# A change to a kernel

A Trainium2 kernel in raw Bass. Each change is traced through the code before it is run; then its result is given, and at the end why.

## The kernel

This version passes the check below. Parts that the changes do not touch are left out, as marked.

~~~python
import concourse.bass as bass
from concourse import mybir
from contextlib import ExitStack
ALU = mybir.AluOpType
ACT = mybir.ActivationFunctionType
AX = mybir.AxisListType
F32 = mybir.dt.float32
I32 = mybir.dt.int32
U32 = mybir.dt.uint32
P = 128
LN_EPS = 1e-5
TINY = 1e-12
ROW_BITS = 7
NODE_BITS = 13
PAD_NODE = (1 << NODE_BITS) - 1
KEY_BASE = 0x20000000
def make_plan(levels):
    plan = []
    for k in range(1, ROW_BITS + 1):
        plan += [("plain", "A", k, j) for j in range(k - 1, -1, -1)]
    for k in range(ROW_BITS + 1, levels + 1):
        plan.append(("enter", "B", k, k - 1))
        plan += [("plain", "B", k, j) for j in range(k - 2, ROW_BITS - 1, -1)]
        plan.append(("enter", "A", k, ROW_BITS - 1))
        plan += [("plain", "A", k, j) for j in range(ROW_BITS - 2, -1, -1)]
    return plan
def inner(x, w, part):
    v = x[:, part[0]:part[1], :].rearrange("p t (g b l) -> p (t g) b l", b=2, l=w)
    return v[:, :, 0, :], v[:, :, 1, :]
def directed(x, w, a, d, part):
    v = x[:, part[0]:part[1], :].rearrange("p t (g d a b l) -> p (t g) d a b l", d=2, a=a, b=2, l=w)
    return v[:, :, d, :, 0, :], v[:, :, d, :, 1, :]
def outer(x, u, nb):
    n = nb // (2 * u) * (2 * u)
    pairs = []
    if n:
        v = x[:, 0:n, :].rearrange("p (q b u) m -> p q b (u m)", b=2, u=u)
        pairs.append((v[:, :, 0, :], v[:, :, 1, :]))
    left = nb - n - u
    if left > 0:
        pairs.append((x[:, n:n + left, :], x[:, n + u:nb, :]))
        return pairs, (n + left, n + u)
    return pairs, (n, nb)
# ... lines 44 to 58 left out
        def pick(x, d):
            v = x[:, 0:12, :].rearrange("p (q d b) m -> p q d b m", d=2, b=2)
            return v[:, :, d, 0, :], v[:, :, d, 1, :]
# ... lines 62 to 68 left out
def run(eng, n, unroll, head, body):
    end = head + (n - head) // unroll * unroll
    for i in range(head):
        body(i, i % unroll)
    if end > head:
        with eng.Fori(0, (end - head) // unroll) as turn:
            for u in range(unroll):
                body(turn * unroll + (head + u), (head + u) % unroll)
    for i in range(end, n):
        body(i, i % unroll)
def after(eng, sem, i, lag, per=1):
    if isinstance(i, int) and i < lag:
        return
    eng.wait_ge(sem, (i - lag + 1) * per)
def bcast(ap, axis, n):
    v = ap.unsqueeze(axis)
    shape = list(v.shape)
    shape[axis] = n
    return v.broadcast_to(shape)
def gps_layer(nc, x, src, dst, W, Wl, Wr, gnn_b, w_qkv, mem_kv, w_out, b_out, g_out, g_pre,
              router_w, w1, b1, w2, b2, out):
    N, D = x.shape
    E = src.shape[0]
    HD, C = Wl.shape
    _, MH, MD, MEM = mem_kv.shape
    HID = MH * MD
    NE, _, F = w1.shape
    T = -(-N // P)
    TAIL = N - (T - 1) * P
    SCALE = float(MD) ** -0.5
    KC = D // P
    TS = 7
    NS = T // TS
    PARTS = ((0, 2), (2, 5), (5, 7))
    SLOTS = [(2 * TS * P * (b - a) + NE * (P - 1)) // P for a, b in PARTS]
    SLOT0 = [sum(SLOTS[:p]) for p in range(len(PARTS))]
    NSLOT = sum(SLOTS)
    assert T == TS * NS and HID == P and D == HD * C and F == D
    BLK = P * P
    NB = -(-E // BLK)
    LEVELS = (NB * BLK - 1).bit_length()
    assert NB == 13 and LEVELS == 18 and N <= PAD_NODE
    FULL = (NB - 1) * BLK
    ROWS = (E - FULL) // P
    REST = E - FULL - ROWS * P
    HALVES = ((0, 8), (8, NB))
    GT = 2
    GE = GT * P
    RING = 8
    HOTS = 8
    NG = (E + T * (GE - 1)) // GE
    GW = C + HD
    RW = D + HD
    GC = -(-NG // P)
# ... lines 123 to 125 left out
    table_d = nc.dram_tensor("gather_table", (T * P, GW), F32).ap()
    sorted_d = nc.dram_tensor("sorted_edges", (NB * BLK * 2,), F32).ap()
    groups_d = nc.dram_tensor("group_table", (2, P * GC), I32).ap()
    bases_d = nc.dram_tensor("group_bases", (P * GC,), F32).ap()
    slots_d = [nc.dram_tensor(f"slot_rows{p}", (n * P, D), F32).ap() for p, n in enumerate(SLOTS)]
    expert_d = [nc.dram_tensor(f"expert_rows{p}", (n * P, D), F32).ap() for p, n in enumerate(SLOTS)]
    with ExitStack() as ctx:
        def sb(name, shape, dt=F32):
            return ctx.enter_context(nc.sbuf_tensor(name, shape, dt))
        def sem(name):
            return ctx.enter_context(nc.semaphore(name))
        ps = ctx.enter_context(nc.psum_tensor("ps", [P, 8, 512], F32))
        ident = sb("ident", [P, P])
        ones = sb("ones", [P, P])
        lane = sb("lane", [P, P])
        lane_i = sb("lane_i", [P, P], I32)
        row_i = sb("row_i", [P, 1], I32)
        rowf = sb("rowf", [P, 1])
        sign7 = sb("sign7", [P, 1])
        eps_t = sb("eps_t", [P, 1])
        base = sb("base", [P, T, D])
        mv = sb("mv", [P, T, 2])
        rstd = sb("rstd", [P, T])
        rstd1 = sb("rstd1", [P, T])
        nmr = sb("nmr", [P, T])
        rsc = sb("rsc", [P, T])
        tmpT = sb("tmpT", [P, T])
        el_all = sb("el_all", [P, T, HD + 1])
        big = sb("big", [P, T * RW])
        kv = big[:, 0:T * 2 * HID].rearrange("p (t c) -> p t c", t=T)
        att = big[:, 0:T * D].rearrange("p (t c) -> p t c", t=T)
        acc = big[:, :].rearrange("p (t c) -> p t c", t=T)
        n_sort = NB * P
        A_Q, A_TB = 0, T * HID
        A_E = A_TB + T * GW
        A_K = A_E + 2 * n_sort
        A_END1 = A_K + 3 * n_sort
        A_W1, A_W2 = 0, NE * KC * F
        A_B = A_W2 + NE * KC * D
        A_F = A_B + 2 * NE * D
        A_END2 = max(A_F + TS * D + 18 * D, A_END1 + P * GC)
        A_G = A_K
        arena = sb("arena", [P, max(A_END1, A_END2)])
        q_all = arena[:, A_Q:A_TB].rearrange("p (t c) -> p t c", t=T)
        tb = arena[:, A_TB:A_E].rearrange("p (t c) -> p t c", t=T)
        src_i = arena[:, A_E:A_E + n_sort].bitcast(I32).rearrange("p (t l) -> p t l", t=NB)
# ... lines 172 to 178 left out
        b2_b = arena[:, A_B + NE * D:A_F].rearrange("p (e f) -> p e f", e=NE)
        low = arena[:, A_F:A_F + TS * D].rearrange("p (t c) -> p t c", t=TS)
        def pages(first, n):
            return [arena[:, A_F + (TS + first + i) * D:A_F + (TS + first + i + 1) * D] for i in range(n)]
        slot_y, hidT, slot_o, tokT = pages(0, 4), pages(4, 2), pages(6, 3), pages(9, 3)
        back = [arena[:, A_F + i * 2 * D:A_F + (i + 1) * 2 * D].rearrange("p (c d) -> p c d", c=2) for i in range(3)]
# ... lines 185 to 192 left out
        assert P * GC <= A_END2 - A_END1 and A_G + GT * (RING * GW + (HOTS + 2) * P + 2 * RW) <= A_END1
        wcat = sb("wcat", [P, KC, GW + HD + 3 * HID])
        CQ = GW + HD
        wlr = sb("wlr", [2 * HD, C])
        wlrT = sb("wlrT", [C, 2 * HD])
        gpre_t = sb("gpre_t", [P, KC])
        wout_s = sb("wout_s", [P, D])
        rows_b = sb("rows_b", [P, 2, D])
        gnnb_t = sb("gnnb_t", [P, C])
        mk_t = sb("mk_t", [P, 2, MEM])
        rw_s = sb("rw_s", [NE, D])
# ... lines 204 to 226 left out
        DLAG, PLAG = 5, 1
        trow = sb("trow", [3, P * GC + RING], I32)
        kd = [sb(f"kd{i}", [P, GT, 2]) for i in range(RING)]
        def ring(start, n, width):
            return [arena[:, start + i * GT * width:start + (i + 1) * GT * width].rearrange("p (c w) -> p c w", c=GT) for i in range(n)]
# ... lines 232 to 273 left out
        s_base = sem("s_base")
# ... lines 275 to 305 left out
        s_pd = sem("s_pd")
# ... lines 307 to 309 left out
        s_fill = sem("s_fill")
        s_eexp = sem("s_eexp")
        s_sd = sem("s_sd")
        s_y = sem("s_y")
# ... lines 314 to 320 left out
        s_sy = [sem(f"s_sy{i}") for i in range(len(slot_y))]
        s_sTp = sem("s_sTp")
        s_sT = sem("s_sT")
        s_h = sem("s_h")
# ... lines 325 to 335 left out
        at = {}
        def sl(i, n=1):
            return slice(i, i + n) if isinstance(i, int) else bass.ds(i, n)
        NW = 14
        FIRST = 1
        assert RING * GE <= FIRST * BLK
        EARLY = 30
        LATE = [(EARLY, 39), (39, T)]
        COUNTS = [0, 0, 13, 8, 12, 16]
        assert sum(COUNTS) == T
        CTX = [(0, 21), (21, T)]
        ROWS_AT = 6
        CHUNKS = [(0, 11), (11, 24), (24, 38), (38, T)]
        assert (LEVELS - ROW_BITS) == ROWS_AT + len(CHUNKS) + 1
        pd = [0]
        seen = {}
        def part_of(j):
            return max(p for p in range(len(PARTS)) if SLOT0[p] <= j)
        def stores_before(q, j):
            return 16 * len(range(q, j, len(slot_o)))
        LATE_ST = NS - 1
        AT = {"elu": 0, "x2": 1, "stats": 2, "sd": 3, "rstd": 4, "max": 5, "y": 5, "lexp": 6, "turn": 6, "top": 7, "copy": 7, "logits": 8,
              "add": 9, "max6": 16, "lexp6": 17, "top6": 18, "rank": 20, "slots": 21}
        MERGE = {}
        for t in range(PARTS[0][0] * TS, PARTS[0][1] * TS):
            MERGE[SLOT0[1] + 10 + 2 * t] = t
        for t in range(PARTS[1][0] * TS, PARTS[1][1] * TS):
            MERGE[SLOT0[2] + 9 + (t - PARTS[1][0] * TS) * 5 // 4] = t
        LAG = 4
        assert max(MERGE) < NSLOT + LAG and len(MERGE) == PARTS[1][1] * TS and NS == 7
        def merged_by(s):
            return [t for q, t in MERGE.items() if q == s - 3 and t % TS == TS - 1]
        def gathered(g, u):
            return (g - u) * (16 * GT // RING) + 16 * GT
        def loaded(g, u):
            return (g - u) * (16 // RING) + 16
        def blocks_of(eng, row, g):
            return nc.values_load_multi_w_load_instructions(
                trow[row:row + 1, sl(g, RING)], engines=[eng.engine], min_val=0, max_val=T - 1,
                skip_runtime_bounds_check_because="DVE clamps the block to T - 1 where it works the table out, and the rest of the row is zero")[1]
        def experts_of(eng, j):
            return nc.values_load_multi_w_load_instructions(
                expert[0:1, j:j + 8], engines=[eng.engine], min_val=0, max_val=NE - 1,
                skip_runtime_bounds_check_because="DVE clamps the expert to NE - 1 where it works the table out, and the rest of the row is zero")[1]
        @block.vector
        def _(dve):
            n = [0]
            def step(ins, name=None):
                ins.then_inc(s_step, 1)
                n[0] += 1
                if name:
                    at[name] = n[0]
                dve.wait_ge(s_step, n[0])
# ... lines 389 to 395 left out
            step(dve.tensor_scalar(sign7[:, :], sign7[:, :], 2.0, -1.0, ALU.mult, ALU.add))
            step(dve.memset(el_all[:, :, HD:HD + 1], 1e30), "const")
            dve.wait_ge(s_once, 1)
            small = ps[:, 4, :]
            dve.tensor_copy(wT[:, :, :], small[0:C, 0:KC * P].rearrange("p (k n) -> p k n", k=KC))
            dve.tensor_copy(wlrT[:, :], small[0:C, KC * P:KC * P + 2 * HD])
            o = KC * P + 2 * HD
            dve.tensor_copy(rwT[:, :, :], small[:, o:o + KC * NE].rearrange("p (k e) -> p k e", k=KC))
            o += KC * NE
            step(dve.tensor_copy(gpre_t[:, :], small[:, o:o + KC]), "small")
            for k in range(KC):
                step(dve.tensor_scalar(wcat[:, k, CQ:], wcat[:, k, CQ:], gpre_t[:, k:k + 1], None, ALU.mult))
            dve.wait_ge(s_once, 2)
            step(dve.tensor_copy(wcat[:, :, C:CQ], ps[:, 5, 0:KC * 2 * HD].rearrange("p (k h) -> p k h", k=KC)), "wcat")
            dve.wait_ge(s_xl, 16 * 5)
            for t in range(T):
                ins = dve.bn_stats(stats[:, t, :], base[:, t, :])
            step(ins)
            for t in range(T):
                ins = dve.bn_aggr(mv[:, t, :], stats[:, t, :])
            step(ins, "mv")
            dve.wait_ge(s_aonce, 1)
            step(dve.reciprocal(rstd[:, :], tmpT[:, :]))
            step(dve.scalar_tensor_tensor(out=nmr[:, :], in0=mv[:, :, 0], scalar=-1.0, in1=rstd[:, :], op0=ALU.mult, op1=ALU.mult), "nmr")
            step(dve.tensor_scalar(rstd1[:, :], rstd[:, :], 1.0, None, ALU.add))
            step(dve.tensor_tensor(tmpT[:, :], mv[:, :, 1], rstd[:, :], ALU.mult))
            step(dve.tensor_tensor(tmpT[:, :], tmpT[:, :], rstd[:, :], ALU.mult), "norm2")
            dve.wait_ge(s_aonce, 2)
            step(dve.tensor_scalar(tmpT[:, :], tmpT[:, :], TINY, None, ALU.max))
            step(dve.reciprocal(rsc[:, :], tmpT[:, :]))
            step(dve.tensor_scalar(rsc[:, :], rsc[:, :], float(D) ** 0.5, None, ALU.mult), "rsc")
            q4 = q_all[:, :, :].rearrange("p t (h d) -> p (t h) d", h=MH)
            def attention(level, place):
                piece = (level, place)
                if piece == (2, 0):
                    dve.wait_ge(s_kv, T)
                    step(dve.tensor_reduce(kmaxp[:, :], kv[:, 0:T - 1, 0:HID].rearrange("p t c -> p c t"), AX.X, ALU.max))
                    step(dve.tensor_tensor(kmaxp[0:TAIL, :], kmaxp[0:TAIL, :], kv[0:TAIL, T - 1, 0:HID], ALU.max), "kmaxp")
                if piece == (2, 1):
                    dve.wait_ge(s_once, 3)
                    step(dve.tensor_reduce(kmx[:, 0:1], ps[:, 4, 0:P], AX.X, ALU.max))
                    step(dve.tensor_reduce(kmx[:, 1:2], mk_t[:, 0, :], AX.X, ALU.max))
                    step(dve.tensor_tensor(kmx[:, 0:1], kmx[:, 0:1], kmx[:, 1:2], ALU.max))
                    step(dve.tensor_scalar(kmx[:, 2:3], kmx[:, 0:1], -1.0, None, ALU.mult), "nkmx")
                    dve.wait_ge(s_base, T)
                    step(dve.tensor_scalar(kdiag[:, :], ident[:, :], kmx[:, 0:1], None, ALU.mult), "kdiag")
                if piece == (2, 2):
                    dve.wait_ge(s_once, 4)
                    step(dve.tensor_copy(kmaxb[:, :], ps[:, 5, 0:P]), "kmaxb")
                if piece == (2, 3):
                    step(dve.tensor_reduce(qst[:, 0, :], q4, AX.X, ALU.max), "qmax")
                if piece == (3, 0):
                    dve.wait_ge(s_once, 5)
# ... lines 449 to 500 left out
            for kind, side, k, j in plan:
# ... lines 502 to 508 left out
                if kind == "plain" and j >= 2 * ROW_BITS:
                    dve.wait_ge(s_key, m)
                    reads, lone = outer(a, 1 << (j - 2 * ROW_BITS), NB)
                    for (al, ah), (bl, bh) in zip(reads, outer(b, 1 << (j - 2 * ROW_BITS), NB)[0]):
                        dve.tensor_tensor(bl, al, ah, ALU.min).then_inc(s_key, 1)
                        dve.tensor_tensor(bh, al, ah, ALU.max).then_inc(s_key, 1)
                        m += 2
                    dve.tensor_copy(b[:, lone[0]:lone[1], :], a[:, lone[0]:lone[1], :]).then_inc(s_key, 1)
                    m += 1
                    done = [m, m]
                elif kind == "plain":
                    w = 1 << (j if side == "A" else j - ROW_BITS)
                    for h, part in enumerate(HALVES):
# ... lines 522 to 526 left out
                        for (al, ah), (bl, bh), up in views:
                            dve.tensor_tensor(bl, al, ah, ALU.min if up else ALU.max).then_inc(s_key, 1)
                            dve.tensor_tensor(bh, al, ah, ALU.max if up else ALU.min).then_inc(s_key, 1)
                            m += 2
                        done[h] = m
# ... lines 532 to 568 left out
            def logit(g, u, part):
# ... lines 570 to 572 left out
                if part == 0:
                    dve.wait_ge(s_el, g + 1)
                    dve.wait_ge(s_gat[u], gathered(g, u))
                    dve.tensor_tensor(zz[0], pz[:, :, 0:HD], gat[u][:, :, C:GW], ALU.add).then_inc(s_z, 1)
                if part == 1:
                    dve.wait_ge(s_z, g * 3 + 1)
                    dve.scalar_tensor_tensor(out=zz[1], in0=zz[0], scalar=0.2, in1=zz[0], op0=ALU.mult, op1=ALU.max).then_inc(s_z, 1)
                if part == 2:
                    dve.wait_ge(s_z, g * 3 + 2)
                    dve.tensor_tensor(zz[2], pz[:, :, HD:HD + 1].broadcast_to([P, GT, HD]), zz[1], ALU.min).then_inc(s_z, 1)
            def one_hot(g, u):
                dve.wait_ge(s_loc, g + 1)
                after(dve, s_agg, g, HOTS)
                dve.tensor_tensor(hot[u % HOTS][:, :, :], bcast(plane, 1, GT), bcast(loc[u % 2][:, :], 2, P), ALU.is_equal).then_inc(s_hot, 1)
            def weigh(g, u):
                par = u % 2
                dve.wait_ge(s_e, g + 1)
                e4 = bcast(pw, 3, C)
                x4 = bcast(gat[u][:, :, 0:C], 2, HD)
                dve.tensor_tensor(wx[par][:, :, 0:D].rearrange("p c (h d) -> p c h d", h=HD), x4, e4, ALU.mult).then_inc(s_wx, 1)
            def add_up(g, par, b):
                dve.wait_ge(s_agg, g + 1)
                if isinstance(g, int) and g == 0:
                    dve.wait_ge(s_zero, 2)
                after(dve, s_acc, g, 1)
                dve.tensor_tensor(acc[:, bass.ds(b, 1), :], ps[:, 4 + par:5 + par, 0:RW], acc[:, bass.ds(b, 1), :], ALU.add).then_inc(s_acc, 1)
            def group(g, u):
                now = g if isinstance(g, int) else NG // 2
                thinks = 2 <= now < NG + 2
                if u == 0:
                    home[0] = blocks_of(dve, 1, g)
                if thinks:
                    logit(g - 2, (u - 2) % RING, 0)
                if now < NG:
                    one_hot(g, u)
                if thinks:
                    logit(g - 2, (u - 2) % RING, 1)
                if 5 <= now < NG + 5:
                    add_up(g - 5, (u - 5) % 2, home[0][u])
                if thinks:
                    logit(g - 2, (u - 2) % RING, 2)
                if 3 <= now < NG + 3:
                    weigh(g - 3, (u - 3) % RING)
            run(dve, NG, RING, RING, group)
            for g in range(NG, NG + 5):
                group(g, g % RING)
            dve.wait_ge(s_acc, NG)
            def did(ins, name=None):
                ins.then_inc(s_pd, 1)
                pd[0] += 1
                if name:
                    seen[name] = pd[0]
                dve.wait_ge(s_pd, pd[0])
            dn = [den[:, k_, :].rearrange("p (t h) -> p t h", t=TS) for k_ in range(2)]
            def tiles(st):
                return slice(st * TS, st * TS + TS)
            def average(st):
                rows = acc[:, tiles(st), :]
                heads = rows[:, :, 0:D].rearrange("p t (h d) -> p t h d", h=HD)
                did(dve.tensor_scalar(dn[0], rows[:, :, D:RW], TINY, None, ALU.max))
                did(dve.reciprocal(dn[1], dn[0]))
                did(dve.tensor_tensor(heads, heads, bcast(dn[1], 3, C), ALU.mult))
                did(dve.tensor_tensor(heads, heads, bcast(bcast(gnnb_t[:, :], 1, HD), 1, TS), ALU.add))
                did(dve.tensor_scalar(low, rows[:, :, 0:D], 0.0, None, ALU.min), ("neg", st))
            def elu(st):
                rows = acc[:, tiles(st), 0:D]
                dve.wait_ge(s_eexp, st + 1)
                did(dve.scalar_tensor_tensor(out=rows, in0=rows, scalar=0.0, in1=low, op0=ALU.max, op1=ALU.add), ("elu", st))
            def residual(st):
                x2 = base[:, tiles(st), :]
                did(dve.scalar_tensor_tensor(out=x2, in0=acc[:, tiles(st), 0:D], scalar=-1.0, in1=x2, op0=ALU.add, op1=ALU.add))
            def moments(st):
                for t in range(TS):
                    ins = dve.bn_stats(st2[:, t, :], base[:, st * TS + t, :])
                did(ins)
                for t in range(TS):
                    ins = dve.bn_aggr(mv2[:, st * TS + t, :], st2[:, t, :])
                did(ins, ("mv", st))
            def scales(st):
                r = tiles(st)
                dve.wait_ge(s_sd, st + 1)
                did(dve.reciprocal(ln2[:, 1, r], ln2[:, 0, r]))
                did(dve.tensor_scalar(ln2[:, 3, r], ln2[:, 1, r], 1.0, None, ALU.add))
                did(dve.scalar_tensor_tensor(out=ln2[:, 2, r], in0=mv2[:, r, 0], scalar=-1.0, in1=ln2[:, 1, r], op0=ALU.mult, op1=ALU.mult), ("nmr", st))
            r3 = [rt[:, k_, :].rearrange("p (t e) -> p t e", t=TS) for k_ in range(3)]
            logits = ps[:, 7, 0:TS * NE].rearrange("p (t e) -> p t e", t=TS)
            def most(st):
                dve.wait_ge(s_lg, (st + 1) * TS)
                did(dve.tensor_reduce(rs[:, 0, :], logits, AX.X, ALU.max))
                did(dve.tensor_tensor(r3[0], logits, bcast(rs[:, 0, :], 2, NE), ALU.subtract), ("lsub", st))
            def best(st, part=None):
                r = tiles(st)
                if part != 1:
                    dve.wait_ge(s_lexp, st + 1)
                    did(dve.tensor_reduce(rs[:, 1, :], r3[1], AX.X, ALU.add))
                    did(dve.reciprocal(rs[:, 2, :], rs[:, 1, :]))
                    did(dve.tensor_tensor(r3[2], r3[1], bcast(rs[:, 2, :], 2, NE), ALU.mult))
                    for t in range(TS):
                        ins = dve.max(top[:, t, :], r3[2][:, t, :])
                    did(ins)
                    for t in range(TS):
                        ins = dve.max_index(topi[:, t, :], top[:, t, :], r3[2][:, t, :])
                    did(ins)
                if part != 0:
                    did(dve.tensor_copy(topf[:, :, 0:2], topi[:, :, 0:2]))
                    did(dve.tensor_tensor(rs[:, 3, :], top[:, :, 0], top[:, :, 1], ALU.add))
                    did(dve.tensor_scalar(rs[:, 3, :], rs[:, 3, :], TINY, None, ALU.max))
                    did(dve.reciprocal(rs[:, 0, :], rs[:, 3, :]))
                    did(dve.tensor_tensor(share[:, r, :], top[:, :, 0:2], bcast(rs[:, 0, :], 2, 2), ALU.mult))
                    for c in range(2):
                        did(dve.tensor_tensor(chosen[:, c, r, :], bcast(lane[:, 0:NE], 1, TS), topf[:, :, c:c + 1].broadcast_to([P, TS, NE]), ALU.is_equal))
                    did(dve.tensor_tensor(taken[:, r, :], chosen[:, 0, r, :], chosen[:, 1, r, :], ALU.add), ("taken", st))
            def ranks(p):
# ... lines 686 to 734 left out
            def add_b1(j, e):
                dve.wait_ge(s_h, j + 1)
                if j >= 2:
                    dve.wait_ge(s_gTp, j - 1)
                dve.tensor_tensor(hid[j % 2][:, :].unsqueeze(1), ps[:, 1 + j % 2:2 + j % 2, 0:D], b1_b[:, bass.ds(e, 1), :], ALU.add).then_inc(s_hb, 1)
            def add_b2(j, e):
                r = j % len(slot_o)
                dve.wait_ge(s_o, j + 1)
                if j >= len(slot_o):
                    dve.wait_ge(s_so[r], 16 * (j // len(slot_o)))
                dve.tensor_tensor(slot_o[r].unsqueeze(1), ps[:, 4 + j % 2:5 + j % 2, 0:D], b2_b[:, bass.ds(e, 1), :], ALU.add).then_inc(s_ob, 1)
            def merge(t):
                r = t % len(back)
                row = base[:, t, :]
                dve.wait_ge(s_yadd, t // TS + 1)
                dve.wait_ge(s_back[r], 32 * (t // len(back) + 1))
                did(dve.scalar_tensor_tensor(out=row, in0=back[r][:, 0, :], scalar=share[:, t, 0:1], in1=row, op0=ALU.mult, op1=ALU.add))
                dve.scalar_tensor_tensor(out=row, in0=back[r][:, 1, :], scalar=share[:, t, 1:2], in1=row, op0=ALU.mult, op1=ALU.add).then_inc(s_comb, 1)
            named = {}
            L = LATE_ST
# ... lines 755 to 789 left out
        def _(pe):
# ... lines 791 to 807 left out
            def turn_x(i, u):
                pe.wait_ge(s_xn, i + 1)
                after(pe, s_xT, i, 2)
                for k in range(KC):
                    ins = pe.transpose(ps[:, 4 + u, k * P:k * P + P], xn[u][:, k * P:k * P + P], ident[:, :])
                ins.then_inc(s_xTp, 1)
            def project(i, u):
                pe.wait_ge(s_xT, i + 1)
                after(pe, s_kv, i, 2)
                for k in range(KC):
                    ins = pe.matmul(ps[:, 6 + u, 0:CQ + 3 * HID], xnT[u][:, k, :], wcat[:, k, :], start=(k == 0), stop=(k == KC - 1))
                ins.then_inc(s_proj, 1)
            def tile(i, u):
                turn_x(i, u)
                if not (isinstance(i, int) and i == 0):
                    project(i - 1, 1 - u)
            run(pe, EARLY, 2, 4, tile)
            def turn_q(t):
                if t >= 2:
                    pe.wait_ge(s_qT, t - 1)
                pe.transpose(ps[:, 6 + t % 2, 0:P], q_all[:, t, :], ident[:, :]).then_inc(s_qTp, 1)
            def mix(t):
                pe.wait_ge(s_qT, t + 1)
                if t >= 2:
                    pe.wait_ge(s_arow, t - 1)
                pe.matmul(ps[:, 4 + t % 2, 0:D], qT[t % 2], mixw[:, :], start=True, stop=False)
                pe.matmul(ps[:, 4 + t % 2, 0:D], ones[0:1, :], rows_b[0:1, 0, :], start=False, stop=True).then_inc(s_mixp, 1)
# ... lines 835 to 885 left out
            def turn_hot(g, u):
                par = u % 2
                pe.wait_ge(s_hot, g + 1)
                after(pe, s_hT, g, 2)
                for c in range(GT):
                    ins = pe.transpose(ps[:, par, c * P:c * P + P], hot[u % HOTS][:, c, :], ident[:, :])
                ins.then_inc(s_hTp, 1)
            def aggregate(g, u):
                par = u % 2
                pe.wait_ge(s_wx, g + 1)
                after(pe, s_acc, g, 2)
                for c in range(GT):
                    ins = pe.matmul(ps[:, 4 + par, 0:RW], hot[u % HOTS][:, c, :], wx[par][:, c, :], start=(c == 0), stop=(c == GT - 1))
                ins.then_inc(s_agg, 1)
            home = [None]
            def spread_el(g, u, b):
                par = u % 2
                pe.wait_ge(s_hT, g + 1)
                after(pe, s_z, g, 2, 3)
                for c in range(GT):
                    ins = pe.matmul(ps[:, 2 + par, c * (HD + 1):(c + 1) * (HD + 1)], hotT[par][:, c, :],
                                    el_all[:, bass.ds(b, 1), :].rearrange("p a h -> p (a h)"), start=True, stop=True)
                ins.then_inc(s_el, 1)
            def group(g, u):
                now = g if isinstance(g, int) else NG // 2
                if u == 0:
                    home[0] = blocks_of(pe, 2, g)
                if 4 <= now < NG + 4:
                    aggregate(g - 4, (u - 4) % RING)
                if 1 <= now < NG + 1:
                    spread_el(g - 1, (u - 1) % RING, home[0][u])
                if now < NG:
                    turn_hot(g, u)
# ... lines 919 to 921 left out
            def turn(t):
                pe.wait_ge(s_y, t + 1)
                if t:
                    pe.wait_ge(s_yT, t)
                for k in range(KC):
                    ins = pe.transpose(ps[:, 6, k * P:k * P + P], acc[:, t, k * P:k * P + P], ident[:, :])
                ins.then_inc(s_yTp, 1)
            def route(t):
                pe.wait_ge(s_yT, t + 1)
                st, c = t // TS, t % TS
                if c == 0 and st:
                    pe.wait_ge(s_pd, seen[("lsub", st - 1)])
                    for p in range(len(PARTS)):
                        if ("ranked", p) in seen and PARTS[p][1] <= st:
                            pe.wait_ge(s_pd, seen[("ranked", p)])
                for k in range(KC):
                    ins = pe.matmul(ps[:, 7, c * NE:(c + 1) * NE], tokT[t % len(tokT)][:, k * P:k * P + P], rwT[:, k, :], start=(k == 0), stop=(k == KC - 1))
                ins.then_inc(s_lg, 1)
            def count_up(p):
                pe.wait_ge(s_pd, seen[("taken", PARTS[p][1] - 1)])
                t0, t1 = PARTS[p][0] * TS, PARTS[p][1] * TS
                w_ = (t1 - t0) * NE
                rows = taken[:, t0:t1, :].rearrange("p t e -> p (t e)")
                pe.matmul(ps[:, 7, 0:w_], ltri[:, :], rows, start=True, stop=True)
                pe.matmul(ps[:, 7, 256:256 + w_], ones[:, :], rows, start=True, stop=True).then_inc(s_rank, 1)
            for st in range(NS - 1):
                for p in range(len(PARTS) - 1):
# ... lines 949 to 955 left out
            def turn_slot(j):
                r = j % len(slot_y)
                pe.wait_ge(s_sy[r], 16 * (j // len(slot_y) + 1))
                if j:
                    pe.wait_ge(s_sT, j)
                for k in range(KC):
                    ins = pe.transpose(ps[:, 0, k * P:k * P + P], slot_y[r][:, k * P:k * P + P], ident[:, :])
                ins.then_inc(s_sTp, 1)
            def hidden(j, e):
                pe.wait_ge(s_sT, j + 1)
                if j >= 2:
                    pe.wait_ge(s_hb, j - 1)
                for k in range(KC):
                    ins = pe.matmul(ps[:, 1 + j % 2, 0:F], slot_T[j % 2][:, k, :], w1_s[:, bass.ds(e, 1), k, :].rearrange("p a f -> p (a f)"), start=(k == 0), stop=(k == KC - 1))
                ins.then_inc(s_h, 1)
            def turn_hidden(j):
                pe.wait_ge(s_g, j + 1)
                if j:
                    pe.wait_ge(s_gT, j)
                for k in range(KC):
                    ins = pe.transpose(ps[:, 3, k * P:k * P + P], hid[j % 2][:, k * P:k * P + P], ident[:, :])
                ins.then_inc(s_gTp, 1)
            def outward(j, e):
                pe.wait_ge(s_gT, j + 1)
                if j >= 2:
                    pe.wait_ge(s_ob, j - 1)
                for k in range(KC):
                    ins = pe.matmul(ps[:, 4 + j % 2, 0:D], hidT[j % 2][:, k * P:k * P + P], w2_s[:, bass.ds(e, 1), k, :].rearrange("p a f -> p (a f)"), start=(k == 0), stop=(k == KC - 1))
                ins.then_inc(s_o, 1)
# ... lines 985 to 994 left out
                if s < NSLOT:
                    turn_slot(s)
                if 1 <= s < NSLOT + 1:
                    if (s - 1) % 8 == 0:
                        named.update(zip(range(s - 1, s + 7), experts_of(pe, s - 1)))
                    hidden(s - 1, named[s - 1])
                if 2 <= s < NSLOT + 2:
                    turn_hidden(s - 2)
                if 3 <= s < NSLOT + 3:
                    outward(s - 3, named[s - 3])
        @block.scalar
        def _(act):
            act.wait_ge(s_step, at["mv"])
            act.activation(tmpT[:, :], mv[:, :, 1], ACT.Sqrt, bias=eps_t[:, 0:1]).then_inc(s_aonce, 1)
            act.wait_ge(s_step, at["norm2"])
            act.activation(tmpT[:, :], tmpT[:, :], ACT.Sqrt, scale=float(D)).then_inc(s_aonce, 1)
            act.wait_ge(s_step, at["rsc"])
            def normalise(i, u):
                after(act, s_xTp, i, 2)
                row = base[:, i, :] if isinstance(i, int) else base[:, sl(i), :].rearrange("p a c -> p (a c)")
                act.activation(xn[u][:, :], row, ACT.Identity, bias=nmr[:, sl(i)], scale=rstd[:, sl(i)]).then_inc(s_xn, 1)
                act.activation(row, row, ACT.Identity, bias=nmr[:, sl(i)], scale=rstd1[:, sl(i)]).then_inc(s_base, 1)
            def copy_xT(i, u):
                act.wait_ge(s_xTp, i + 1)
                after(act, s_proj, i, 2)
                act.activation(xnT[u][:, :, :], ps[:, 4 + u, 0:D].rearrange("p (k n) -> p k n", k=KC), ACT.Copy).then_inc(s_xT, 1)
            def store(i, u):
                act.wait_ge(s_proj, i + 1)
                proj = ps[:, 6 + u:7 + u, :]
                act.activation(tb[:, sl(i), :], proj[:, :, 0:GW], ACT.Copy)
                act.activation(el_all[:, sl(i), 0:HD], proj[:, :, GW:CQ], ACT.Copy)
                act.activation(q_all[:, sl(i), :], proj[:, :, CQ:CQ + HID], ACT.Copy, scale=rsc[:, sl(i)])
                act.activation(kv[:, sl(i), :], proj[:, :, CQ + HID:CQ + 3 * HID], ACT.Copy, scale=rsc[:, sl(i)]).then_inc(s_kv, 1)
            def tile(i, u):
                now = i if isinstance(i, int) else T // 2
                if now < T:
                    normalise(i, u)
                if 1 <= now < T + 1:
                    copy_xT(i - 1, 1 - u)
                if 2 <= now:
                    store(i - 2, u)
            run(act, EARLY, 2, 2, tile)
            def count_sources(blocks):
                for b in blocks:
                    if b:
                        act.wait_ge(s_cnt, b)
                    act.activation(junk, src_i, ACT.Sign, bias=nthr[:, b:b + 1], accum_out=cnt[:, b:b + 1]).then_inc(s_cnt, 1)
            def copy_qT(t):
                act.wait_ge(s_qTp, t + 1)
                if t >= 2:
                    act.wait_ge(s_mixp, t - 1)
                act.activation(qT[t % 2], ps[:, 6 + t % 2, 0:P], ACT.Copy).then_inc(s_qT, 1)
            def row(t):
                act.wait_ge(s_mixp, t + 1)
                act.activation(att[:, t, :], ps[:, 4 + t % 2, 0:D], ACT.Copy)
                if t:
                    act.wait_ge(s_arow, t)
                act.activation(sq[:, :], ps[:, 4 + t % 2, 0:D], ACT.Square, accum_out=ss[:, t:t + 1]).then_inc(s_arow, 1)
            def attention(piece):
# ... lines 1054 to 1057 left out
                if piece == 2:
                    act.wait_ge(s_step, at["nkmx"])
                    act.activation(mexp[:, :], mk_t[:, 0, :], ACT.Exp, bias=kmx[:, 2:3]).then_inc(s_aonce, 1)
                if piece == 3:
                    for c in range(NS):
                        act.wait_ge(s_ksub, c + 1)
                        kc = kv[:, TS * c:TS * c + TS, 0:HID]
                        act.activation(kc, kc, ACT.Exp).then_inc(s_kexp, 1)
                if piece == 4:
                    act.wait_ge(s_soft, 1)
                    act.activation(q_all[:, :, :], q_all[:, :, :], ACT.Exp).then_inc(s_aonce, 1)
                if 0 <= piece - ROWS_AT < len(CHUNKS):
                    t0, t1 = CHUNKS[piece - ROWS_AT]
# ... lines 1071 to 1075 left out
                    act.wait_ge(s_arow, t1)
                    act.activation(ss[:, t0:t1], ss[:, t0:t1], ACT.Sqrt, scale=1.0 / D).then_inc(s_aonce, 1)
            act.wait_ge(s_edges, 96)
            turns = 0
# ... lines 1080 to 1096 left out
            for n_, (c0, c1) in enumerate(((0, kept), (kept, T * RW))):
                act.wait_ge(s_scaled, 3 * (len(CHUNKS) - 1 + n_))
                act.activation(big[:, c0:c1], ones[:, 0:1].broadcast_to([P, c1 - c0]), ACT.Copy, scale=0.0).then_inc(s_zero, 1)
            def load_expert(e):
                if e == 0:
                    act.wait_ge(s_tab, 16)
                    act.wait_ge(s_qTp, T)
                act.dma_start(w1_s[:, e, :, :], w1[e].rearrange("(k p) f -> p k f", p=P)).then_inc(s_ew, 16)
                act.dma_start(w2_s[:, e, :, :], w2[e].rearrange("(k p) f -> p k f", p=P)).then_inc(s_ew, 16)
                if e == NE - 1:
                    act.wait_ge(s_srt, 16)
                    for rows, d in ((b1_b, b1), (b2_b, b2)):
                        act.dma_start(rows.rearrange("p e f -> p (e f)"), d.rearrange("e f -> (e f)").partition_broadcast(P)).then_inc(s_ew, 16)
            def weights(g, u):
                par = u % 2
                act.wait_ge(s_z, g * 3 + 3)
                after(act, s_agg, g, 2)
                after(act, s_wx, g, 1)
                z_in = zed[par][:, 2, :].rearrange("p (c h) -> p c h", c=GT)
                act.activation(pw, z_in, ACT.Exp)
                act.activation(wx[par][:, :, D:RW], z_in, ACT.Exp).then_inc(s_e, 1)
            def copy_hot(g, u):
                par = u % 2
                act.wait_ge(s_hTp, g + 1)
                after(act, s_el, g, 2)
                act.activation(hotT[par][:, :, :], ps[:, par, 0:GT * P].rearrange("p (c n) -> p c n", c=GT), ACT.Copy).then_inc(s_hT, 1)
            def locate(g, u):
                act.wait_ge(s_kd[u], loaded(g, u))
                after(act, s_hot, g, 2)
                act.activation(loc[u % 2][:, :], kd[u][:, :, 0], ACT.Identity, bias=bases[:, sl(g)]).then_inc(s_loc, 1)
            def group(g, u):
                now = g if isinstance(g, int) else NG // 2
                if now < NG:
                    locate(g, u)
                if 1 <= now < NG + 1:
                    copy_hot(g - 1, (u - 1) % RING)
                if 3 <= now < NG + 3:
                    weights(g - 3, (u - 3) % RING)
                if isinstance(g, int) and g < NE:
                    load_expert(g)
            assert NE <= RING
            act.wait_ge(s_row, 64)
            run(act, NG, RING, RING, group)
            for g in range(NG, NG + 3):
                group(g, g % RING)
            def exp_low(st):
                act.wait_ge(s_pd, seen[("neg", st)])
                act.activation(low, low, ACT.Exp).then_inc(s_eexp, 1)
            def root(st):
                r = slice(st * TS, st * TS + TS)
                act.wait_ge(s_pd, seen[("mv", st)])
                act.activation(ln2[:, 0, r], mv2[:, r, 1], ACT.Sqrt, bias=eps_t[:, 0:1]).then_inc(s_sd, 1)
            def normal(t):
                act.wait_ge(s_pd, seen[("nmr", t // TS)])
                act.activation(acc[:, t, 0:D], base[:, t, :], ACT.Identity, bias=ln2[:, 2, t:t + 1], scale=ln2[:, 1, t:t + 1]).then_inc(s_y, 1)
            def copy_turned(t):
                act.wait_ge(s_yTp, t + 1)
                if t >= len(tokT):
                    act.wait_ge(s_lg, t - len(tokT) + 1)
                act.activation(tokT[t % len(tokT)], ps[:, 6, 0:D], ACT.Copy).then_inc(s_yT, 1)
            def plus_normal(t):
                if t % TS == 0:
                    act.wait_ge(s_y, t + TS)
                ins = act.activation(base[:, t, :], base[:, t, :], ACT.Identity, bias=ln2[:, 2, t:t + 1], scale=ln2[:, 3, t:t + 1])
                if t % TS == TS - 1:
                    ins.then_inc(s_yadd, 1)
            def exp_logits(st):
                act.wait_ge(s_pd, seen[("lsub", st)])
                act.activation(rt[:, 1, :], rt[:, 0, :], ACT.Exp).then_inc(s_lexp, 1)
            exp_low(0)
            for st in range(NS - 1):
                root(st)
                if st:
# ... lines 1170 to 1177 left out
            def copy_slot(j):
                act.wait_ge(s_sTp, j + 1)
                if j >= 2:
                    act.wait_ge(s_h, j - 1)
                act.activation(slot_T[j % 2].rearrange("p k n -> p (k n)"), ps[:, 0, 0:D], ACT.Copy).then_inc(s_sT, 1)
            def gelu(j):
                act.wait_ge(s_hb, j + 1)
                act.activation(hid[j % 2][:, :], hid[j % 2][:, :], ACT.Gelu).then_inc(s_g, 1)
            def copy_hidden(j):
                act.wait_ge(s_gTp, j + 1)
                if j >= 2:
                    act.wait_ge(s_o, j - 1)
                act.activation(hidT[j % 2], ps[:, 3, 0:D], ACT.Copy).then_inc(s_gT, 1)
            first = LATE_ST * TS
            for s in range(NSLOT + LAG):
# ... lines 1193 to 1196 left out
                if 0 <= s - AT["y"] < 4:
                    for t in range(2 * (s - AT["y"]), min(TS, 2 * (s - AT["y"]) + 2)):
                        normal(first + t)
                if 0 <= s - AT["copy"] < TS:
# ... lines 1201 to 1212 left out
        def _(pool):
            pool.memset(src_i[:, NB - 1, :], PAD_NODE).then_inc(s_pad, 1)
            pool.memset(dst_i[:, NB - 1, :], 0).then_inc(s_pad, 1)
            pool.memset(trow[:, :], 0).then_inc(s_pad, 1)
            pool.memset(base[:, T - 1, :], 0.0).then_inc(s_pad, 1)
            pool.memset(ident[:, :], 0.0).then_inc(s_pad, 1)
            pool.memset(ltri[:, :], 1.0).then_inc(s_pad, 1)
            pool.memset(ones[:, :], 1.0).then_inc(s_const, 1)
            pool.iota(lane_i[:, :], [[1, P]], base=0, channel_multiplier=0).then_inc(s_const, 1)
            pool.iota(row_i[:, :], [[1, 1]], base=0, channel_multiplier=GC).then_inc(s_const, 1)
            pool.wait_ge(s_pad, 6)
            pool.affine_select(out=ltri[:, :], in_=ltri[:, :], compare_op=ALU.is_gt, fill=0.0, base=0,
                               pattern=[[1, P]], channel_multiplier=-1).then_inc(s_const, 1)
            pool.affine_select(out=ident[:, :], in_=ident[:, :], compare_op=ALU.not_equal, fill=1.0, base=0,
                               pattern=[[-1, P]], channel_multiplier=1).then_inc(s_const, 1)
            pool.wait_ge(s_step, at["kmaxb"])
            for c in range(NS):
                kc = kv[:, TS * c:TS * c + TS, 0:HID]
                pool.tensor_tensor(kc, kc, bcast(kmaxb[:, :], 1, TS), ALU.subtract).then_inc(s_ksub, 1)
            q4 = q_all[:, :, :].rearrange("p t (h d) -> p (t h) d", h=MH)
            pool.wait_ge(s_step, at["qmax"])
            pool.tensor_tensor(q4, q4, bcast(qst[:, 0, :], 2, MD), ALU.subtract).then_inc(s_soft, 1)
            pool.wait_ge(s_step, at["qrec"])
            pool.tensor_tensor(q4, q4, bcast(qst[:, 1, :], 2, MD), ALU.mult).then_inc(s_soft, 1)
            for c, (t0, t1) in enumerate(CHUNKS):
                pool.wait_ge(s_step, at[f"scale{c}"])
                rows, n_ = att[:, t0:t1, :], t1 - t0
                pool.tensor_tensor(rows, rows, bcast(tmpT[:, t0:t1], 2, D), ALU.mult).then_inc(s_scaled, 1)
                pool.wait_ge(s_scaled, 3 * c + 1)
                pool.tensor_tensor(rows, rows, bcast(rows_b[:, 1, :], 1, n_), ALU.mult).then_inc(s_scaled, 1)
                pool.wait_ge(s_scaled, 3 * c + 2)
                pool.tensor_tensor(base[:, t0:t1, :], base[:, t0:t1, :], rows, ALU.add).then_inc(s_scaled, 1)
            pool.wait_ge(s_tab, 16)
            pool.wait_ge(s_step, at["pair"])
            def gather(g, u):
                pool.wait_ge(s_kd[u], loaded(g, u))
                after(pool, s_wx, g, RING)
                pool.sem_inc(s_carry_pool, 1)
                for c in range(GT):
                    pool.indirect_dma_start(gat[u][:, c, :], None, table_d,
                                            bass.IndirectOffsetOnAxis(ap=kd[u][:, c, 1:2].bitcast(I32), axis=0)).then_inc(s_gat[u], 16)
            run(pool, NG, RING, RING, gather)
            pool.wait_ge(s_fill, 16 * len(PARTS))
            for p, (a, b) in enumerate(PARTS):
                pool.wait_ge(s_pd, seen[("slots", p)])
                pool.wait_ge(s_y, b * TS)
                for t in range(a * TS, b * TS):
                    for c in range(2):
                        pool.indirect_dma_start(slots_d[p], bass.IndirectOffsetOnAxis(ap=slot_i[:, t, c:c + 1], axis=0),
                                                acc[:, t, 0:D], None).then_inc(s_scat[p], 16)
            pool.wait_ge(s_pd, seen[("elu", NS - 1)])
            for p, (a, b) in enumerate(PARTS):
                for q, r in enumerate(s_so):
                    pool.wait_ge(r, stores_before(q, SLOT0[p] + SLOTS[p]))
                for t in range(a * TS, b * TS):
                    r = t % len(back)
                    if t >= len(back):
                        pool.wait_ge(s_comb, t - len(back) + 1)
                    for c in range(2):
                        pool.indirect_dma_start(back[r][:, c, :], None, expert_d[p],
                                                bass.IndirectOffsetOnAxis(ap=slot_i[:, t, c:c + 1], axis=0)).then_inc(s_back[r], 16)
        @block.sync
        def _(sp):
            loads = [(wcat[:, k, 0:C], W[k * P:k * P + P, :]) for k in range(KC)]
            loads += [(wcat[:, k, CQ:], w_qkv[k * P:k * P + P, :]) for k in range(KC)]
            loads += [(wlr[0:HD, :], Wr), (wlr[HD:2 * HD, :], Wl), (rw_s[:, :], router_w), (wout_s[:, :], w_out)]
            loads += [(gpre_r[:, :], g_pre.rearrange("(k p) -> k p", p=P))]
            loads += [(mk_t[:, a, :], mem_kv[a].rearrange("h d m -> (h d) m")) for a in range(2)]
            for dst_, src_ in loads:
                sp.dma_start(dst_, src_).then_inc(s_w, 16)
            sp.dma_start(rows_b[:, 0, :], b_out.partition_broadcast(P)).then_inc(s_w, 16)
            sp.dma_start(rows_b[:, 1, :], g_out.partition_broadcast(P)).then_inc(s_w, 16)
            sp.dma_start(gnnb_t[:, :], gnn_b.partition_broadcast(P)).then_inc(s_w, 16)
            sp.wait_ge(s_pad, 6)
            xm = x[0:(T - 1) * P, :].rearrange("(t p) c -> p t c", p=P)
            for c in range(4):
                sp.dma_start(base[:, 12 * c:12 * c + 12, :], xm[:, 12 * c:12 * c + 12, :]).then_inc(s_xl, 16)
            sp.dma_start(base[0:TAIL, T - 1, :], x[(T - 1) * P:N, :]).then_inc(s_xl, 16)
            for buf, d in ((src_i, src), (dst_i, dst)):
                sp.dma_start(buf[:, 0:NB - 1, :], d[0:FULL].rearrange("(t m l) -> m t l", m=P, l=P)).then_inc(s_edges, 16)
# ... lines 1293 to 1295 left out
            sp.wait_ge(s_step, at["nought"])
            for p, n_ in enumerate(SLOTS):
                sp.dma_start(slots_d[p].rearrange("(j p) c -> p j c", p=P), bcast(nought, 1, n_)).then_inc(s_fill, 16)
            sp.wait_ge(s_kv, T)
            sp.dma_start(table_d.rearrange("(t p) c -> p t c", p=P), tb).then_inc(s_tab, 16)
# ... lines 1301 to 1328 left out
            def store_out(t0, t1):
                sp.wait_ge(s_comb, t1)
                if t1 < T:
                    rows = out[0:(T - 1) * P, :].rearrange("(t p) c -> p t c", p=P)
                    sp.dma_start(rows[:, t0:t1, :], base[:, t0:t1, :]).then_inc(s_out, 16)
                else:
                    assert t0 == T - 1
                    sp.dma_start(out[(T - 1) * P:N, :], base[0:TAIL, T - 1, :]).then_inc(s_out, 16)
                stores[0] += 1
            def load_slot(j):
                r = j % len(slot_y)
                if j in SLOT0:
                    p = SLOT0.index(j)
                    sp.wait_ge(s_scat[p], 32 * TS * (PARTS[p][1] - PARTS[p][0]))
                if j >= len(slot_y):
                    sp.wait_ge(s_sTp, j - len(slot_y) + 1)
                p = part_of(j)
                o = (j - SLOT0[p]) * P
                sp.dma_start(slot_y[r], slots_d[p][o:o + P, :]).then_inc(s_sy[r], 16)
            def store_slot(j):
                r = j % len(slot_o)
                sp.wait_ge(s_ob, j + 1)
                p = part_of(j)
                o = (j - SLOT0[p]) * P
                sp.dma_start(expert_d[p][o:o + P, :], slot_o[r]).then_inc(s_so[r], 16)
# ... lines 1354 to 1369 left out
_INS = ["x", "src", "dst", "L0_gnn_W", "L0_gnn_Wl", "L0_gnn_Wr", "L0_gnn_b", "L0_mix_w_qkv", "L0_mix_mem_kv", "L0_mix_w_out",
        "L0_mix_b_out", "L0_mix_g_out", "L0_mix_g_pre", "L0_ffn_router_w", "L0_ffn_w1", "L0_ffn_b1", "L0_ffn_w2", "L0_ffn_b2"]
_OUTS = [((6250, 256), "float32")]
def kernel(**inputs):
# ... lines 1374 to 1379 left out
    for name in _INS:
        a = _np.ascontiguousarray(inputs[name])
        arrays[f"in_{name}_dram"] = a
        args.append(nc.dram_tensor(f"in_{name}_dram", a.shape, _mybir.dt.from_np(a.dtype), kind="ExternalInput").ap())
    for i, (shape, dtype) in enumerate(_OUTS):
        dt = _mybir.dt.from_np(_np.dtype(dtype))
        args.append(nc.dram_tensor(f"out_{i}_dram", shape, dt, kind="ExternalOutput").ap())
# ... lines 1387 to 1390 left out
~~~

## The check

Each version is built for the chip and then run in the instruction-level simulator with its race detector on. The run must end, and the outputs must be finite and agree with the reference within bounds. A version can fail by a data race, a semaphore race, a deadlock, NaN or inf, wrong values, a read of memory that it has not written, or a refusal by the build. The simulator fills memory that was never written with NaN and refuses most reads of bytes that still belong to an earlier tile.

## Change 1, to the kernel above

~~~diff
--- before.py
+++ after.py
@@ -147,6 +147,7 @@
         mv = sb("mv", [P, T, 2])
         rstd = sb("rstd", [P, T])
         rstd1 = sb("rstd1", [P, T])
+        nmr1 = sb("nmr1", [P, T])
         nmr = sb("nmr", [P, T])
         rsc = sb("rsc", [P, T])
         tmpT = sb("tmpT", [P, T])
@@ -358,11 +359,13 @@
               "add": 9, "max6": 16, "lexp6": 17, "top6": 18, "rank": 20, "slots": 21}
         MERGE = {}
         for t in range(PARTS[0][0] * TS, PARTS[0][1] * TS):
-            MERGE[SLOT0[1] + 10 + 2 * t] = t
+            MERGE[SLOT0[1] + 27 + t * 3 // 2] = t
         for t in range(PARTS[1][0] * TS, PARTS[1][1] * TS):
             MERGE[SLOT0[2] + 9 + (t - PARTS[1][0] * TS) * 5 // 4] = t
         LAG = 4
         assert max(MERGE) < NSLOT + LAG and len(MERGE) == PARTS[1][1] * TS and NS == 7
+        def pace(p, n):
+            return (0, n * 7 // 10, SLOTS[0] - 5 + n)[p]
         def merged_by(s):
             return [t for q, t in MERGE.items() if q == s - 3 and t % TS == TS - 1]
         def gathered(g, u):
@@ -418,6 +421,7 @@
             step(dve.reciprocal(rstd[:, :], tmpT[:, :]))
             step(dve.scalar_tensor_tensor(out=nmr[:, :], in0=mv[:, :, 0], scalar=-1.0, in1=rstd[:, :], op0=ALU.mult, op1=ALU.mult), "nmr")
             step(dve.tensor_scalar(rstd1[:, :], rstd[:, :], 1.0, None, ALU.add))
+            step(dve.tensor_scalar(nmr1[:, :], nmr[:, :], -1.0, None, ALU.add))
             step(dve.tensor_tensor(tmpT[:, :], mv[:, :, 1], rstd[:, :], ALU.mult))
             step(dve.tensor_tensor(tmpT[:, :], tmpT[:, :], rstd[:, :], ALU.mult), "norm2")
             dve.wait_ge(s_aonce, 2)
@@ -632,15 +636,13 @@
                 did(dve.tensor_scalar(dn[0], rows[:, :, D:RW], TINY, None, ALU.max))
                 did(dve.reciprocal(dn[1], dn[0]))
                 did(dve.tensor_tensor(heads, heads, bcast(dn[1], 3, C), ALU.mult))
-                did(dve.tensor_tensor(heads, heads, bcast(bcast(gnnb_t[:, :], 1, HD), 1, TS), ALU.add))
-                did(dve.tensor_scalar(low, rows[:, :, 0:D], 0.0, None, ALU.min), ("neg", st))
+                did(dve.tensor_tensor(heads, heads, bcast(bcast(gnnb_t[:, :], 1, HD), 1, TS), ALU.add), ("avg", st))
             def elu(st):
-                rows = acc[:, tiles(st), 0:D]
                 dve.wait_ge(s_eexp, st + 1)
-                did(dve.scalar_tensor_tensor(out=rows, in0=rows, scalar=0.0, in1=low, op0=ALU.max, op1=ALU.add), ("elu", st))
+                did(dve.scalar_tensor_tensor(out=low, in0=low, scalar=1.0, in1=base[:, tiles(st), :], op0=ALU.min, op1=ALU.add))
             def residual(st):
                 x2 = base[:, tiles(st), :]
-                did(dve.scalar_tensor_tensor(out=x2, in0=acc[:, tiles(st), 0:D], scalar=-1.0, in1=x2, op0=ALU.add, op1=ALU.add))
+                did(dve.scalar_tensor_tensor(out=x2, in0=acc[:, tiles(st), 0:D], scalar=0.0, in1=low, op0=ALU.max, op1=ALU.add), ("x2", st))
             def moments(st):
                 for t in range(TS):
                     ins = dve.bn_stats(st2[:, t, :], base[:, st * TS + t, :])
@@ -1013,7 +1015,7 @@
                 after(act, s_xTp, i, 2)
                 row = base[:, i, :] if isinstance(i, int) else base[:, sl(i), :].rearrange("p a c -> p (a c)")
                 act.activation(xn[u][:, :], row, ACT.Identity, bias=nmr[:, sl(i)], scale=rstd[:, sl(i)]).then_inc(s_xn, 1)
-                act.activation(row, row, ACT.Identity, bias=nmr[:, sl(i)], scale=rstd1[:, sl(i)]).then_inc(s_base, 1)
+                act.activation(row, row, ACT.Identity, bias=nmr1[:, sl(i)], scale=rstd1[:, sl(i)]).then_inc(s_base, 1)
             def copy_xT(i, u):
                 act.wait_ge(s_xTp, i + 1)
                 after(act, s_proj, i, 2)
@@ -1140,8 +1142,10 @@
             for g in range(NG, NG + 3):
                 group(g, g % RING)
             def exp_low(st):
-                act.wait_ge(s_pd, seen[("neg", st)])
-                act.activation(low, low, ACT.Exp).then_inc(s_eexp, 1)
+                act.wait_ge(s_pd, seen[("avg", st)])
+                if st:
+                    act.wait_ge(s_pd, seen[("x2", st - 1)])
+                act.activation(low, acc[:, st * TS:st * TS + TS, 0:D], ACT.Exp).then_inc(s_eexp, 1)
             def root(st):
                 r = slice(st * TS, st * TS + TS)
                 act.wait_ge(s_pd, seen[("mv", st)])
@@ -1258,9 +1262,12 @@
                 pool.wait_ge(s_y, b * TS)
                 for t in range(a * TS, b * TS):
                     for c in range(2):
+                        begun = pace(p, 2 * (t - a * TS) + c)
+                        if begun:
+                            pool.wait_ge(s_sTp, begun)
                         pool.indirect_dma_start(slots_d[p], bass.IndirectOffsetOnAxis(ap=slot_i[:, t, c:c + 1], axis=0),
                                                 acc[:, t, 0:D], None).then_inc(s_scat[p], 16)
-            pool.wait_ge(s_pd, seen[("elu", NS - 1)])
+            pool.wait_ge(s_pd, seen[("x2", NS - 1)])
             for p, (a, b) in enumerate(PARTS):
                 for q, r in enumerate(s_so):
                     pool.wait_ge(r, stores_before(q, SLOT0[p] + SLOTS[p]))
~~~

### Trace

1. The diff, hunk by hunk.
- A new SBUF tensor `nmr1` [P, T] F32, 49*4 = 196 bytes per partition.
- `MERGE` for part 0 moves to `SLOT0[1] + 27 + t * 3 // 2`; a new function `pace(p, n)` appears.
- DVE: one more `step` writes `nmr1 = nmr - 1`.
- DVE: `average` loses the `min` into `low` and names its last op "avg". `elu` becomes `low = min(low, 1) + base`. `residual` becomes `base = max(acc, 0) + low`, named "x2".
- ACT: `normalise` rewrites the base row with bias `nmr1`.
- ACT: `exp_low` waits on "avg" and the earlier "x2", then writes `low = Exp(acc)`.
- Pool: the scatter loop waits on `s_sTp` for `pace`; the wait before the gathers names "x2" where it named "elu".

2. Arithmetic. The old result was max(h,0) + exp(min(h,0)) - 1 + base. The new one is max(h,0) + min(exp(h),1) + base', with base' = x*(rstd+1) + nmr - 1. Since exp is monotone, min(exp(h),1) equals exp(min(h,0)), and the -1 enters once, through `nmr1`. Later Pool adds to `base` are linear and keep it. Could exp(h) overflow? That needs h above about 88, while h is a softmax-weighted average of projected normalised features plus a bias. Padding rows have acc zero and the denominator clamped by `TINY`, so h is the bias. Values stay finite.

3. Does another reader of `base` see the shifted value? `xn` is computed from `row` before the in-place update, in both the int and the loop form. After that update, the printed readers before `residual` are the Pool add and the new `elu`. `moments`, `plus_normal`, `merge` and `store_out` come after `residual`, where the -1 belongs.

4. `nmr1` ordering. `step(dve.tensor_scalar(nmr1...))` stands after the `nmr` step, and each `step` waits for itself. ACT starts `normalise` after `act.wait_ge(s_step, at["rsc"])`, which is later in DVE order. The counts in `at` are recomputed at build. `ALU.add` with an immediate on SBUF fp32 is the same form as the neighbouring `rstd1` op. All T columns are written.

5. `low` as a buffer, first trip. `low` sits at A_F in the arena, over which the edge-group rings may lie. Before, DVE made the first write after `dve.wait_ge(s_acc, NG)`. Now ACT makes it, after waiting for `seen[("avg", 0)]`, and those `did` increments come after the same `s_acc` wait. The ordering carries over.

6. `low`, middle trip, st = 3. `exp_low(3)` overwrites bytes that `elu(2)` read and wrote and that `residual(2)` reads. It waits for `seen[("x2", 2)]`, the completion of `residual(2)`. The removed `neg` write on DVE was ordered by the `s_pd` wait in `did`; this wait replaces it. DVE's `elu(3)` waits `s_eexp` >= 4, so it sees the new exponentials, and `did` separates `elu` from `residual`. Reading `acc` in `exp_low` follows "avg", its last DVE write. `normal` overwrites `acc` only after "nmr" of that stage, which follows `elu`, hence `s_eexp`.

7. Can the new "x2" wait close a cycle? It needs `residual(st-1)`, which needs `elu(st-1)`, whose own semaphore wait is only for the previous `exp_low`. `root(st-1)` waits on "mv", which is later than "x2" in DVE order, so nothing of the current `exp_low` is needed for it. The order of the stage calls on DVE is partly left out, but `AT` has elu 0 before x2 1 for the last stage. The dictionary keys exist because the vector block is traced before the scalar and Pool blocks.

8. `elu` now reads `base` earlier than `residual` did. Are Pool's additions complete? The second zeroing of `big` waits `s_scaled` >= 3*(3+1) = 12, all four chunks, and `add_up` at g = 0 waits `s_zero` >= 2. DVE therefore passed every base addition long before `average`.

9. The first three buffers of `back` cover A_F to A_F + 6D, inside `low`'s 7D. The last reader of `low` is now `residual(6)`, and Pool waits `seen[("x2", NS - 1)]`. A leftover "elu" wait would have been too early; it was replaced.

10. `pace` values. NE is not printed; `NE <= RING` and `dve.max` used with eight results suggest 8. Then SLOTS = 4600//128 = 35, 6392//128 = 49, 35; SLOT0 = 0, 35, 84; NSLOT = 119. Part 1 has n = 0..41, giving waits 0..28. Part 2 has n = 0..27, giving 30..57.

11. Deadlock over part 1? `s_sTp` = 28 needs `turn_slot(27)`, whose load lies in part 0 and waits only on `s_scat[0]` = 32*14 = 448. Pool issues those scatters without pacing (`pace` is 0). No part 1 scatter is needed. n = 0 and 1 issue no wait.

12. Deadlock over part 2? `s_sTp` = 57 needs slots 0..56, all below 84. Slots 35..56 need `s_scat[1]`, already issued by Pool in order. DVE must not be stuck in a merge that Pool has yet to feed: the first merge key is 35 + 27 = 62, while `turn_slot(56)` is PE step 56. In general the margin is SLOTS[0]+27 against SLOTS[0]+22, so NE does not matter. With the old key 35 + 10 = 45 the suspicion would have been real; the moved table removes it. The late stage's "slots" is set for step 21.

13. `MERGE` keys. Offsets t*3//2 for 0..13 are 0,1,3,4,6,7,9,10,12,13,15,16,18,19: distinct, 62..81. Part 1 gives 84+9 = 93 up to 93+25 = 118: distinct. Length is 35, and 118 < 123, so the assert holds. Merges remain in t order, as `s_comb` waits require. Part 1 gathers wait for stores of slots below 84, before the merge at 93. `store_out` follows by the key, three steps later, through `merged_by`.

14. Delayed scatters read `acc[:, t, 0:D]` later. Later printed writers of `acc` are `normal` for stage 6 tiles, which part 2 awaits with `s_y` >= 49. No printed write lands on earlier tiles. `s_sTp` is incremented by PE alone and never cleared in the printed lines, so an extra Pool waiter adds no ambiguity.

15. Operands: every new DVE operand starts at partition 0 in SBUF and is fp32; the Trainium skill's quadrant hazard for Vector inputs needs different start quadrants. `Exp` from a strided `acc` view has matching [P,7,256] shapes.

16. Weighing: the riskiest new access is ACT's overwrite of `low`, closed by the "x2" wait; the riskiest wait is `pace(2, 27)` = 57, closed by the first merge at step 62. Residual doubt is in omitted loop lines. The forecast is a pass.

Verdict before the run: it passes the check (chance of passing: 85 in 100).

### Result

The version passed the check. It also gave the right result on a Trainium2 chip.

## Why change 1 passed

A near version deadlocked:

~~~text
DeadlockException: Deadlock detected!
simulate(): machine quiescent with 8 timeline(s) still parked — deadlock:
  Core 0: DVE waits for PL, PL waits for PE, PE waits for ACT, ACT waits for DVE.
  The program has branches, so an instruction said to be still to come may never run.
  Core 0: DVE is stuck at I-3753 (TensorScalarPtr, kernel.py:753): s_back0 (Sem193) is 0 and must be >= 32. PL I-15777 (DMACopy, kernel.py:1279) would add 16, but comes 37 instructions after I-15705, where PL is stuck; 17 more instructions would add to it.
[cut]
~~~

From that version to this one:

~~~diff
--- before.py
+++ after.py
@@ -360,5 +360,5 @@
         MERGE = {}
         for t in range(PARTS[0][0] * TS, PARTS[0][1] * TS):
-            MERGE[SLOT0[1] + 10 + 2 * t] = t
+            MERGE[SLOT0[1] + 27 + t * 3 // 2] = t
         for t in range(PARTS[1][0] * TS, PARTS[1][1] * TS):
             MERGE[SLOT0[2] + 9 + (t - PARTS[1][0] * TS) * 5 // 4] = t
@@ -366,5 +366,5 @@
         assert max(MERGE) < NSLOT + LAG and len(MERGE) == PARTS[1][1] * TS and NS == 7
         def pace(p, n):
-            return (0, n * 7 // 10, SLOTS[0] - 3 + n * 3 // 2)[p]
+            return (0, n * 7 // 10, SLOTS[0] - 5 + n)[p]
         def merged_by(s):
             return [t for q, t in MERGE.items() if q == s - 3 and t % TS == TS - 1]
~~~

The new waits in Pool's scatter loop could most easily have broken it. Pool issues every paced scatter before any gather into `back`, so the last wait, `pace(2, 27)`, must be met before DVE blocks in the first `merge`. With NE taken as 8, `SLOTS[0]` is 35: `SLOTS[0] - 5 + n` ends at 57, and `MERGE[SLOT0[1] + 27 + t * 3 // 2]` puts the first merge at step 62. NE cancels: the offsets are 22 and 27. `turn_slot(56)` supplies the 57th `s_sTp` before DVE asks for `s_back[0]`.

The near version had `SLOTS[0] - 3 + n * 3 // 2`, ending at 72, and a first merge at 45. DVE then stopped in `merge` with `s_back0` at 0 of 32, while Pool, 37 instructions short of its first gather, waited for PE; `s_sTp` is the only semaphore of PE's that Pool's code waits on, so it was at a paced wait. The printed cycle goes on with PE waiting for ACT and ACT for DVE; the printed part names no semaphore there, but `gelu` waits for DVE's `s_hb`. Both edits are needed by the arithmetic: 57 against 45 and 72 against 62 fail too (not run).

The rule comes from the code: Pool's program order puts all scatters ahead of the gathers. For `st` above 0, ACT's new write to `low` is ordered after the previous stage's reads by the wait on `seen[("x2", st - 1)]`.

The trace in hindsight. The forecast was right. Step 12 decided it, comparing 57 with 62 and naming the old 45 as the real danger; the near run bears that out, though its pace also rose to 72.

Step 9 is false in "A leftover "elu" wait would have been too early": after the change no `did` records the name "elu", so `seen[("elu", NS - 1)]` would raise a missing key while the kernel is built (not run).

Step 11 is false in "waits only on `s_scat[0]`": `load_slot(27)` itself waits for `s_sTp` to reach 24, and the `s_scat[0]` wait stands at slot 0. Its conclusion holds, since no part 1 scatter is needed.

Step 10 guessed NE as 8; the margin does not depend on it. Steps 7, 12 and 13 rested in part on left-out loop order, where DVE's merges and the stage calls stand. The pass settles those doubts for the simulator, and the chip run gave the right result.

To carry over. When waits are added to a queue that must finish its scatters before it issues gathers, compare the largest value awaited with the progress the other engines can reach before they first block on a gather.
